# A change to a kernel

A Trainium2 kernel in raw Bass. Each change is traced through the code before it is run; then its result is given, and at the end why.

## The inputs

From the reference program:

~~~python
kernel_name = 'mk_macaron_d1_jaxref_r8_bf0d4b'
_drawn_inputs = setup_inputs
def setup_inputs(seed: int=0):
    np.random.seed(seed)
    _w = jnp.asarray
    def _L0_attn_setup():
        import jax, jax.numpy as jnp
        import numpy as np
        DIM = 128
        HEADS = 16
        HEAD_DIM = 64
        WINDOW = 64
        key = jax.random.key(seed)
        ks = jax.random.split(key, 9)
        s = lambda fan_in: 1.0 / np.sqrt(fan_in)
        x = jax.random.normal(ks[0], (2, 256, DIM), dtype=jnp.float32)
        W1 = jax.random.uniform(ks[1], (DIM, DIM), jnp.float32, -s(DIM), s(DIM))
        b1 = jax.random.uniform(ks[2], (DIM,), jnp.float32, -s(DIM), s(DIM))
        W2 = jax.random.uniform(ks[3], (DIM, DIM), jnp.float32, -s(DIM), s(DIM))
        b2 = jax.random.uniform(ks[4], (DIM,), jnp.float32, -s(DIM), s(DIM))
        Wg = jax.random.uniform(ks[5], (3 * HEADS * HEAD_DIM, DIM), jnp.float32, -s(DIM), s(DIM))
        bg = jax.random.uniform(ks[6], (3 * HEADS * HEAD_DIM,), jnp.float32, -s(DIM), s(DIM))
        Wo = jax.random.uniform(ks[7], (DIM, HEADS * HEAD_DIM), jnp.float32, -s(HEADS * HEAD_DIM), s(HEADS * HEAD_DIM))
        bo = jax.random.uniform(ks[8], (DIM,), jnp.float32, -s(HEADS * HEAD_DIM), s(HEADS * HEAD_DIM))
        return {'x': x, 'W1': W1, 'b1': b1, 'W2': W2, 'b2': b2, 'Wg': Wg, 'bg': bg, 'Wo': Wo, 'bo': bo}
    _L0_attn_in = _L0_attn_setup()
    def _L0_ffn_setup():
        import jax, jax.numpy as jnp
        import numpy as np
        DIM = 128
        HIDDEN = 384
        SCALE = 1.0 / 127.0
        def _dequant(w_int, dtype):
            return w_int.astype(dtype) * jnp.asarray(SCALE, dtype)
        key = jax.random.key(seed)
        k_x, k_g, k_u, k_d = jax.random.split(key, 4)
        x = jax.random.normal(k_x, (4, 256, DIM), dtype=jnp.float32)
        w_gate = jax.random.randint(k_g, (HIDDEN, DIM), -127, 128, dtype=jnp.int32)
        w_up = jax.random.randint(k_u, (HIDDEN, DIM), -127, 128, dtype=jnp.int32)
        w_down = jax.random.randint(k_d, (DIM, HIDDEN), -127, 128, dtype=jnp.int32)
        return {'x': x, 'w_gate': w_gate, 'w_up': w_up, 'w_down': w_down}
    _L0_ffn_in = _L0_ffn_setup()
    _d = {'L0_attn_x': _L0_attn_in['x'], 'L0_attn_W1': _L0_attn_in['W1'], 'L0_attn_b1': _L0_attn_in['b1'], 'L0_attn_W2': _L0_attn_in['W2'], 'L0_attn_b2': _L0_attn_in['b2'], 'L0_attn_Wg': _L0_attn_in['Wg'], 'L0_attn_bg': _L0_attn_in['bg'], 'L0_attn_Wo': _L0_attn_in['Wo'], 'L0_attn_bo': _L0_attn_in['bo'], 'L0_ffn_w_gate': _L0_ffn_in['w_gate'], 'L0_ffn_w_up': _L0_ffn_in['w_up'], 'L0_ffn_w_down': _L0_ffn_in['w_down']}
    _x0 = _d['L0_attn_x']
    _d['L0_attn_x'] = jax.random.normal(jax.random.fold_in(jax.random.key(seed), 1), (4, 1024, 128), dtype=_x0.dtype)
    del _x0
    return _d
def setup_inputs(seed=0):
    import zlib
    import numpy as np
    out = dict(_drawn_inputs(seed))
    spreads = {}
    factors = {'L0_attn_W1': 8.0,
     'L0_attn_b1': 8.0,
     'L0_attn_W2': 8.0,
     'L0_attn_b2': 8.0,
     'L0_attn_Wg': 8.0,
     'L0_attn_bg': 8.0,
     'L0_attn_Wo': 8.0,
     'L0_attn_bo': 8.0}
    for name, (base, spread) in spreads.items():
        noise = np.random.default_rng([zlib.crc32(name.encode()), seed]).standard_normal(out[name].shape)
        drawn = base * np.exp(spread * noise) if base else spread * noise
        out[name] = jnp.asarray(drawn.astype(out[name].dtype))
    for name, factor in factors.items():
        out[name] = (out[name] * factor).astype(out[name].dtype)
    return out
~~~

## The kernel

This version passes the check below. Parts that the changes do not touch are left out, as marked.

~~~python
from contextlib import ExitStack
import concourse.bass as bass
from concourse import mybir
F32 = mybir.dt.float32
F32R = mybir.dt.float32r
BF16 = mybir.dt.bfloat16
I32 = mybir.dt.int32
ALU = mybir.AluOpType
ACT = mybir.ActivationFunctionType
AX = mybir.AxisListType
P = 128
BANK = 512
MASKED = -3.0e38
EPS = 1e-5
class Tally:
    def __init__(self, sem, events, step=1):
        self.sem, self.events, self.step = sem, list(events), step
        self.per_pass = len(self.events) * step
    def after(self, event, turn):
        return (turn + 1) * self.per_pass + (self.events.index(event) + 1) * self.step
    def before(self, event, turn):
        return turn * self.per_pass + (self.events.index(event) + 1) * self.step
def macaron(nc, x, w1t, b1, w2t, b2, wqkvt, bqk, bv, wot, bo, wgatet, wupt, wdownt, out):
    TOK, D = x.shape
    BATCH, N = 4, TOK // 4
    DH, WINDOW = 64, 64
    PAIRS = wot.shape[0] // P
    TURNS = BATCH * PAIRS
    HID = wgatet.shape[1]
    HB = HID // P
    FS = 1.0 / 127.0
    CH = 512
    CHUNKS = TOK // CH
    CT = CH // P
    assert D == P and N == 1024 and CH == BANK
    STEPS = N // P
    at_step = [0, 7, 2, 6, 1, 5, 3, 4]
    width = [min(q * P + P + WINDOW, N) for q in at_step]
    blocks = [-(-w // P) for w in width]
    groups = [-(-2 * n // 4) for n in blocks]
    T_LAG, PV_LAG = 3, 5
    HEADS = "AB"
    SCORE = (0, 2)
    TRANSPOSED = (4, 5)
    ATTEND = 6
    MISC = 7
    ATTEND_AT = {5: 0, 7: 1, 1: 2, 3: 3}
    OUTPUTS = {6: "o0", 0: "o1", 2: "o2", 4: "o3"}
    JOBS = {1: "v0", 2: "v1", 3: "k0", 4: "k1", 5: "q0", 6: "q1"}
    FIRST = {"k0": 4, "k1": 5, "q0": 6, "q1": 3}
    JOB_ORDER = list(JOBS.values())
    T_BANK = {"ln1": 1, "ln2": 7}
    DOWN = 0
    WORK = 7
    def mask_pieces(c):
        lo, hi = at_step[c] * P + WINDOW, width[c]
        cuts = [lo] + [b for b in (BANK,) if lo < b < hi] + [hi]
        return [(a // BANK, a % BANK, a - lo, b - a) for a, b in zip(cuts, cuts[1:])]
    with ExitStack() as ctx:
        def sb(name, shape, dt=F32):
            return ctx.enter_context(nc.sbuf_tensor(name, shape, dt))
        def sem(name):
            return ctx.enter_context(nc.semaphore(name))
# ... lines 64 to 94 left out
        LNS = ["ln1", "ln2"]
# ... lines 96 to 108 left out
        banks = ctx.enter_context(nc.psum_tensor("banks", [P, 8, BANK], F32))
# ... lines 110 to 124 left out
        def phase(name, lns):
            t = Phase()
            T = lambda n, ev, step=1: Tally(sem(f"{name}_{n}"), ev, step)
# ... lines 128 to 142 left out
            t.h = T("h", ["h"])
            return t
        pa, pd = phase("a", LNS), phase("d", LNS[:1])
        T = lambda n, ev, step=1: Tally(sem(n), ev, step)
        by_head = [f"{c}{h}" for c in range(STEPS) for h in HEADS]
        scored = T("scored", by_head)
        maxed = T("maxed", by_head)
        exped = T("exped", by_head)
        inverted = T("inverted", range(STEPS))
        normed = T("normed", by_head)
        turned = T("turned", [(c, g) for c in range(STEPS) for g in range(groups[c])])
        taken = [T("taken_scalar", [(c, g) for c in range(STEPS) for g in range(0, groups[c], 2)]),
                 T("taken_vector", [(c, g) for c in range(STEPS) for g in range(1, groups[c], 2)])]
        attended = T("attended", range(STEPS // 2))
        attn_out = T("attn_out", range(STEPS // 2))
        proj = T("proj", ["k0", "k1", "q0", "q1", "v0", "v1"])
        qk_high = T("qk_high", ["k0", "k1", "q0", "q1"])
        qk_done = T("qk_done", ["k0", "k1", "q0", "q1"])
        v_done = T("v_done", ["v0", "v1"])
        wo_done = T("wo_done", ["o0", "o1", "o2", "o3"])
        wo_added = T("wo_added", ["o0", "o1", "o2", "o3"])
        slots = T("slots", ["h", "w", "q", "b"], 16)
        credits = {
            "sync": [slots],
            "vector": [maxed, inverted, taken[1], v_done, wo_added, qk_done],
            "scalar": [exped, taken[0], attn_out, qk_high],
            "tensor": [scored, turned, attended, proj, wo_done],
            "gpsimd": [normed],
        }
        for t in (pa, pd):
            credits["vector"] += [*t.stat.values(), t.xlo, t.hid, t.x1]
            credits["gpsimd"] += [*t.rstd.values(), t.norm["ln1"], t.biased]
            credits["tensor"] += [*t.tr.values(), t.gu, t.down, t.m1, t.m2]
            credits["scalar"] += [*t.copied.values(), t.silu, t.y1, t.h]
        credits["vector"] += [pa.norm["ln2"]]
        def done(eng, tally, event, t):
            if t >= 0:
                eng.wait_ge(tally.sem, tally.after(event, t))
        def chunk(t):
            return slice(t * CH, (t + 1) * CH)
        def give_credits(eng, name):
            for t in credits[name]:
                eng.sem_inc(t.sem, t.per_pass)
        def half(h):
            return slice(DH * h, DH * h + DH)
        def back(i, c, lag):
            return (i, c - lag) if c >= lag else (i - 1, c - lag + STEPS)
        def two_back(i, c):
            p = c // 2
            return (p - 2, i) if p >= 2 else (p + 2, i - 1)
        def last_pair(i, p):
            return (p - 1, i) if p else (STEPS // 2 - 1, i - 1)
        def job_turn(job, i):
            return i + 1 if job[0] in "kq" else i - 1 if job in ("o1", "o2", "o3") else i
        def runs(job, carry, more):
            return more if job[0] in "kq" else carry or job not in ("o1", "o2", "o3")
        block = ctx.enter_context(nc.Block())
        @block.sync
        def _(sp):
# ... lines 202 to 204 left out
            x_parts = [slice(0, CT), slice(CT, 2 * CT), slice(2 * CT, TOK // P)]
            sp.dma_start(resident[:, x_parts[0], :], x_src[:, x_parts[0], :]).then_inc(x_loaded[0], 16)
            for dst, src in ((iload[:, 0:HID], wgatet), (iload[:, HID:2 * HID], wupt),
                             (iload[:, 2 * HID:3 * HID].rearrange("p (j n) -> p j n", j=HB), wdownt.rearrange("(j p) n -> p j n", p=P))):
                sp.dma_start(dst, src).then_inc(ints_loaded, 16)
            for k in (1, 2):
                sp.dma_start(resident[:, x_parts[k], :], x_src[:, x_parts[k], :]).then_inc(x_loaded[k], 16)
            for dst, src in (
                (w1_sb[:], w1t), (w2_sb[:], w2t), (b1_sb[:], b1), (b2_sb[:], b2),
                (bqk_sb[:], bqk.rearrange("p (g t) -> p g t", t=2)), (bv_sb[:], bv),
                (wo_sb[:], wot.rearrange("(g p) n -> p g n", p=P)), (bo_row[:], bo), (wq_sb[:], wqkvt[:, 0:PAIRS * P]),
            ):
                sp.dma_start(dst, src).then_inc(loaded, 16)
            w_src = wqkvt.rearrange("p (t g n) -> p t g n", t=3, n=P)
            def load_slots(n, r):
                h_at = sp.snap((n // PAIRS) * N) if not isinstance(n, int) else 0
                g_at = sp.snap(n % PAIRS) if not isinstance(n, int) else n
                if not isinstance(n, int):
                    sp.wait_ge(proj.sem, proj.after("v1", n - 2))
                    sp.wait_ge(qk_done.sem, qk_done.after("q1", n - 2))
                if not (isinstance(n, int) and n == 0):
                    sp.wait_ge(slots.sem, slots.after("b", n - 1))
                sp.dma_start(hslot[r][:], h_sb[:, bass.ds(h_at, N)]).then_inc(slots.sem, 16)
                sp.dma_start(wslot[r][:, 1:3, :].unsqueeze(2), w_src[:, 1:3, bass.ds(g_at, 1), :]).then_inc(slots.sem, 16)
                sp.dma_start(wslot[r][:, 0:1, :], wq_sb[:].rearrange("p (g n) -> p g n", n=P)[:, bass.ds(g_at, 1), :]).then_inc(slots.sem, 16)
                sp.dma_start(bslot[r][:].unsqueeze(1), bqk_sb[:, bass.ds(g_at, 1), :]).then_inc(slots.sem, 16)
            sp.wait_ge(bq_scaled, 2)
            sp.wait_ge(pa.h.sem, pa.h.after("h", N // CH - 1))
            load_slots(0, 0)
            load_slots(1, 1)
            sp.wait_ge(pa.h.sem, pa.h.after("h", CHUNKS - 1))
            with sp.Fori(0, TURNS // 2 - 1) as i:
                load_slots(i * 2 + 2, 0)
                load_slots(i * 2 + 3, 1)
            out_dst = out.rearrange("(k p) d -> p k d", p=P)
            with sp.Fori(0, CHUNKS) as t:
                at = sp.snap(t * CT)
                sp.wait_ge(pd.x1.sem, pd.x1.after("x", t))
                sp.dma_start(out_dst[:, bass.ds(at, CT), :], resident[:, bass.ds(at, CT), :]).then_inc(stored, 16)
            sp.wait_ge(stored, 16 * CHUNKS)
        @block.gpsimd
        def _(pool):
# ... lines 247 to 258 left out
            def rstd_of(ph, ln, t):
                done(pool, ph.stat[ln], f"a{CT - 1}", t)
                done(pool, ph.norm[ln], "n3", t - 3)
                pool.sem_inc(idle, 1)
                nc.gpsimd.tensor_scalar(veps[ln][:], mv[ln][t % 3][:, :, 1], EPS, None, ALU.add).then_inc(ph.rstd[ln].sem, 1)
                done(pool, ph.rstd[ln], "e", t)
                nc.gpsimd.tensor_tensor(rstd[ln][t % 3][:], veps[ln][:], mhalf[:], ALU.pow).then_inc(ph.rstd[ln].sem, 1)
            def layernorm(ph, t):
                done(pool, ph.rstd["ln1"], "r", t)
                done(pool, ph.tr["ln1"], "t", t - 2)
                pool.sem_inc(idle, 1)
                for k in range(CT):
                    nc.gpsimd.tensor_scalar(xn["ln1"][t % 2][:, k, :], xres[:, t * CH + k * D:t * CH + (k + 1) * D], mv["ln1"][t % 3][:, k, 0:1],
                                            rstd["ln1"][t % 3][:, k:k + 1], ALU.subtract, ALU.mult).then_inc(ph.norm["ln1"].sem, 1)
            def add_bias(t):
                if t == 0:
                    pool.wait_ge(bo_done, 2)
                done(pool, pa.norm["ln2"], "n3", t)
                here = xres[:, chunk(t)].rearrange("p (k d) -> p k d", d=D)
                nc.gpsimd.tensor_tensor(here, here, bo_all[:].unsqueeze(1).to_broadcast([P, CT, P]), ALU.add).then_inc(pa.biased.sem, 1)
            def feed_forward(ph):
                for t in range(3):
                    rstd_of(ph, "ln1", t)
                    if t < 2:
                        layernorm(ph, t)
                if ph is pa:
                    for c in range(STEPS):
                        if width[c] < blocks[c] * P:
                            for h in range(2):
                                nc.gpsimd.memset(probs[c, h][:, width[c]:], 0.0).then_inc(zeroed, 1)
                for t in range(CHUNKS + 2):
                    if ph is pa and 0 <= t - 2 < CHUNKS:
                        rstd_of(pa, "ln2", t - 2)
                    if t + 2 < CHUNKS:
                        layernorm(ph, t + 2)
                    if ph is pa and 0 <= t - 2 < CHUNKS:
                        add_bias(t - 2)
                    if t + 3 < CHUNKS:
                        rstd_of(ph, "ln1", t + 3)
            feed_forward(pa)
            def normalise(c, i):
                pool.wait_ge(inverted.sem, inverted.after(c, i))
                pool.sem_inc(idle, 1)
                for h in range(2):
                    here = probs[c, h][:, 0:width[c]]
                    nc.gpsimd.tensor_scalar(here, here, recips[:, c, h:h + 1], None, ALU.mult).then_inc(normed.sem, 1)
            with pool.Fori(0, TURNS) as i:
                for c in range(STEPS):
                    normalise(c, i)
            feed_forward(pd)
        @block.scalar
        def _(act):
            give_credits(act, "scalar")
            def queries_keys(name, n, r, bank=MISC):
                kind, j = name[0], int(name[1])
                act.wait_ge(proj.sem, proj.after(name, n))
                nc.scalar.activation((qt if kind == "q" else kt)[r][0][:, j * BANK:(j + 1) * BANK], banks[:, bank, :], ACT.Identity,
                                     bias=bslot[r][:, 0:1] if kind == "q" else bslot[r][:, 1:2]).then_inc(qk_high.sem, 1)
            def copy_transposed(ph, ln, t):
                done(act, ph.tr[ln], "t", t)
                if ln == "ln1":
                    done(act, ph.gu, f"u{HB - 1}", t - 2)
                    nc.scalar.activation(xth[t % 2][:, 0, :], banks[:, T_BANK[ln], :], ACT.Copy).then_inc(ph.copied[ln].sem, 1)
                else:
                    done(act, ph.m1, "m", t - 1)
                    nc.scalar.activation(x2t[:], banks[:, T_BANK[ln], :], ACT.Copy).then_inc(ph.copied[ln].sem, 1)
            def silus(ph, t):
                for j in range(HB):
                    done(act, ph.gu, f"g{j}", t)
                    done(act, ph.hid, f"h{j}", t - 1)
                    nc.scalar.activation(gated[:, j, :], banks[:, 1 + j, :], ACT.Silu, scale=FS).then_inc(ph.silu.sem, 1)
            def inner(t):
                done(act, pa.m1, "m", t)
                done(act, pa.m2, "m", t - 1)
                nc.scalar.activation(y1[:], banks[:, T_BANK["ln2"], :], ACT.Silu, bias=b1_sb[:]).then_inc(pa.y1.sem, 1)
            def hidden_state(t):
                done(act, pa.m2, "m", t)
                nc.scalar.activation(h_sb[:, chunk(t)], banks[:, T_BANK["ln2"], :], ACT.Identity, bias=b2_sb[:]).then_inc(pa.h.sem, 1)
            def feed_forward(ph):
                if ph is pa:
                    copy_transposed(ph, "ln1", 0)
                for t in range(CHUNKS + 3):
                    if t < CHUNKS:
                        silus(ph, t)
                    if ph is pa and t == 0:
                        act.wait_ge(bo_done, 1)
                        nc.scalar.activation(bo_all[:], banks[:, WORK, 0:P], ACT.Copy).then_inc(bo_done, 1)
                    if ph is pa and 0 <= t - 3 < CHUNKS:
                        hidden_state(t - 3)
                    if t + 1 < CHUNKS:
                        copy_transposed(ph, "ln1", t + 1)
                    if ph is pa and 0 <= t - 2 < CHUNKS:
                        if t - 2 == CHUNKS - 1:
                            queries_keys("q0", 0, 0, FIRST["q0"])
                        copy_transposed(pa, "ln2", t - 2)
                        if t - 2 == CHUNKS - 2:
                            queries_keys("k0", 0, 0, FIRST["k0"])
                        if t - 2 == CHUNKS - 1:
                            queries_keys("q1", 0, 0, FIRST["q1"])
                        inner(t - 2)
                        if t - 2 == CHUNKS - 2:
                            queries_keys("k1", 0, 0, FIRST["k1"])
                        if t - 2 == CHUNKS - 1:
                            act.wait_ge(pa.y1.sem, pa.y1.after("y", t - 2))
                            nc.scalar.activation(spare[:], b1_sb[:], ACT.Exp, scale=0.0).then_inc(table, 1)
            feed_forward(pa)
            def exps(c, i):
                act.wait_ge(turned.sem, turned.after((c, groups[c] - 1), i - 1))
                for h in range(2):
                    act.wait_ge(maxed.sem, maxed.after(f"{c}{HEADS[h]}", i))
                    src = banks[:, SCORE[h]:SCORE[h] + 2, :].rearrange("p b n -> p (b n)")[:, 0:width[c]]
                    nc.scalar.activation(probs[c, h][:, 0:width[c]], src, ACT.Exp, bias=negmax[:, c, h:h + 1],
                                         accum_out=sums[:, c, h:h + 1]).then_inc(exped.sem, 1)
            def take(c, g, i):
                act.wait_ge(turned.sem, turned.after((c, g), i))
                act.wait_ge(attended.sem, attended.after(*two_back(i, c)))
                w = min(4, 2 * blocks[c] - 4 * g)
                nc.scalar.activation(probst[c // 2 % 2][:, 4 * g:4 * g + w, c % 2 * P:(c % 2 + 1) * P],
                                     banks[:, TRANSPOSED[g % 2], 0:w * P].rearrange("p (t q) -> p t q", q=P), ACT.Copy).then_inc(taken[0].sem, 1)
            def attention_out(p, i):
                act.wait_ge(attended.sem, attended.after(p, i))
                act.wait_ge(wo_done.sem, wo_done.after(f"o{p}", i - 1))
                nc.scalar.activation(attn[:, p, :], banks[:, ATTEND, 0:2 * P], ACT.Copy).then_inc(attn_out.sem, 1)
            def step(c, i, r, carry=True, more=True):
                ti, tc = back(i, c, T_LAG)
                turning = carry or c >= T_LAG
                if turning:
                    take(tc, 0, ti)
                exps(c, i)
                if turning and groups[tc] > 2:
                    take(tc, 2, ti)
                if c in ATTEND_AT and (carry or c >= PV_LAG):
                    attention_out(ATTEND_AT[c], i if c >= PV_LAG else i - 1)
                job = JOBS.get(c, "none")
                if job[0] in "kq" and runs(job, carry, more):
                    queries_keys(job, job_turn(job, i), 1 - r if job_turn(job, 0) else r)
            for c in range(STEPS):
                step(c, 0, 0, carry=False)
            with act.Fori(0, TURNS // 2 - 1) as i2:
                for c in range(STEPS):
                    step(c, i2 * 2 + 1, 1)
                for c in range(STEPS):
                    step(c, i2 * 2 + 2, 0)
            for c in range(STEPS):
                step(c, TURNS - 1, 1, more=False)
            for c in range(PV_LAG):
                if c < T_LAG:
                    take(c + STEPS - T_LAG, 0, TURNS - 1)
                    if groups[c + STEPS - T_LAG] > 2:
                        take(c + STEPS - T_LAG, 2, TURNS - 1)
                if c == 2:
                    copy_transposed(pd, "ln1", 0)
                if c in ATTEND_AT:
                    attention_out(ATTEND_AT[c], TURNS - 1)
            feed_forward(pd)
        @block.vector
        def _(dve):
            give_credits(dve, "vector")
            nc.vector.memset(ones_row[:], 1.0).then_inc(consts, 1)
            nc.vector.memset(bvx[:], 1.0).then_inc(consts, 1)
            dve.wait_ge(consts, 2)
            def statistics(ph, ln, t):
                done(dve, ph.norm[ln], "n3", t - 3)
                if ln == "ln2":
                    done(dve, ph.x1, "x", t)
                for k in range(CT):
                    nc.vector.bn_stats(stats[ln][t % 2][:, k, :], xres[:, t * CH + k * D:t * CH + (k + 1) * D]).then_inc(ph.stat[ln].sem, 1)
                done(dve, ph.stat[ln], f"s{CT - 1}", t)
                for k in range(CT):
                    nc.vector.bn_aggr(mv[ln][t % 3][:, k, :], stats[ln][t % 2][:, k, :]).then_inc(ph.stat[ln].sem, 1)
            def layernorm2(t):
                done(dve, pa.tr["ln2"], "t", t - 1)
                done(dve, pa.rstd["ln2"], "r", t)
                for k in range(CT):
                    last = nc.vector.tensor_scalar(xn["ln2"][0][:, k, :], xres[:, t * CH + k * D:t * CH + (k + 1) * D], mv["ln2"][t % 3][:, k, 0:1],
                                                   rstd["ln2"][t % 3][:, k:k + 1], ALU.subtract, ALU.mult)
                last.then_inc(pa.norm["ln2"].sem, 1)
            def low(ph, t):
                done(dve, ph.copied["ln1"], "c", t)
                done(dve, ph.gu, f"u{HB - 1}", t - 2)
                nc.vector.tensor_tensor(xth[t % 2][:, 1, :], banks[:, T_BANK["ln1"], :], xth[t % 2][:, 0, :], ALU.subtract).then_inc(ph.xlo.sem, 1)
            def gate(ph, t):
                for j in range(HB):
                    done(dve, ph.silu, f"g{j}", t)
                    done(dve, ph.gu, f"u{j}", t)
                    done(dve, ph.down, "d", t - 2)
                    nc.vector.tensor_tensor(hidden[t % 2][:, j, :], gated[:, j, :], banks[:, 1 + HB + j, :], ALU.mult).then_inc(ph.hid.sem, 1)
            def residual(ph, t):
                done(dve, ph.down, "d", t)
                here = xres[:, chunk(t)]
                nc.vector.scalar_tensor_tensor(out=here, in0=banks[:, DOWN, :], scalar=0.5 * FS * FS, in1=here,
                                               op0=ALU.mult, op1=ALU.add).then_inc(ph.x1.sem, 1)
            def queries_keys_low(name, n, r, bank=MISC):
                kind, j = name[0], int(name[1])
                dve.wait_ge(qk_high.sem, qk_high.after(name, n))
                high, low = (t[:, j * BANK:(j + 1) * BANK] for t in (qt if kind == "q" else kt)[r])
                nc.vector.scalar_tensor_tensor(out=low, in0=banks[:, bank, :], scalar=bslot[r][:, 0:1] if kind == "q" else bslot[r][:, 1:2],
                                               in1=high, op0=ALU.add, op1=ALU.subtract).then_inc(qk_done.sem, 1)
            def feed_forward(ph):
                if ph is pa:
                    for t in range(3):
                        dve.wait_ge(x_loaded[t], 16)
                        statistics(ph, "ln1", t)
                        if t == 0:
                            dve.wait_ge(ints_loaded, 16 * 3)
                            nc.vector.tensor_copy(wff[:], iload[:, 0:2 * HID].rearrange("p (j n) -> p j n", n=P)).then_inc(weights_ready, 1)
                            nc.vector.tensor_copy(wdn[:], iload[:, 2 * HID:3 * HID].rearrange("p (j n) -> p j n", n=P)).then_inc(weights_ready, 1)
                if ph is pa:
                    low(ph, 0)
                    dve.wait_ge(loaded, 16 * 9)
                    for g in range(PAIRS):
                        nc.vector.tensor_scalar(bvx[:, g, :], bvx[:, g, :], bv_sb[:, g:g + 1], None, ALU.mult).then_inc(bvx_ready, 1)
                    nc.vector.tensor_scalar(bqk_sb[:, :, 0], bqk_sb[:, :, 0], DH ** -0.5, None, ALU.mult).then_inc(bq_scaled, 1)
                    nc.vector.tensor_scalar(wq_sb[:], wq_sb[:], DH ** -0.5, None, ALU.mult).then_inc(bq_scaled, 1)
                for t in range(CHUNKS + 2):
                    if t < CHUNKS:
                        gate(ph, t)
                    if ph is pa and 0 <= t - 2 < CHUNKS:
                        layernorm2(t - 2)
                    if t + 1 < CHUNKS:
                        low(ph, t + 1)
                    if t + 3 < CHUNKS:
                        statistics(ph, "ln1", t + 3)
                    if 0 <= t - 1 < CHUNKS:
                        residual(ph, t - 1)
                        if ph is pa:
                            statistics(pa, "ln2", t - 1)
                        if ph is pa and t == CHUNKS:
                            queries_keys_low("k0", 0, 0, FIRST["k0"])
                            queries_keys_low("k1", 0, 0, FIRST["k1"])
            feed_forward(pa)
            def row_max(c, i):
                for h in range(2):
                    dve.wait_ge(scored.sem, scored.after(f"{c}{HEADS[h]}", i))
                    src = banks[:, SCORE[h]:SCORE[h] + 2, :].rearrange("p b n -> p (b n)")[:, 0:width[c]]
                    nc.vector.tensor_reduce(negmax[:, c, h:h + 1], src, AX.X, ALU.max, negate=True).then_inc(maxed.sem, 1)
            def invert(c, i):
                dve.wait_ge(exped.sem, exped.after(f"{c}B", i))
                nc.vector.reciprocal(recips[:, c, :], sums[:, c, :]).then_inc(inverted.sem, 1)
            def take(c, g, i):
                dve.wait_ge(turned.sem, turned.after((c, g), i))
                dve.wait_ge(attended.sem, attended.after(*two_back(i, c)))
                w = min(4, 2 * blocks[c] - 4 * g)
                nc.vector.tensor_copy(probst[c // 2 % 2][:, 4 * g:4 * g + w, c % 2 * P:(c % 2 + 1) * P],
                                      banks[:, TRANSPOSED[g % 2], 0:w * P].rearrange("p (t q) -> p t q", q=P)).then_inc(taken[1].sem, 1)
            def values(name, n, r):
                j = int(name[1])
                dve.wait_ge(proj.sem, proj.after(name, n))
                nc.vector.tensor_copy(vs[r][:, 4 * j:4 * j + 4, :].rearrange("p m d -> p (m d)"), banks[:, MISC, :]).then_inc(v_done.sem, 1)
            def add_output(name, i):
                j = int(name[1])
                first, second = at_step[2 * j:2 * j + 2]
                at = (i // PAIRS) * STEPS + first
                at = at if isinstance(at, int) else dve.snap(at)
                dve.wait_ge(wo_done.sem, wo_done.after(name, i))
                dve.wait_ge(wo_added.sem, wo_added.after(name, i - 1))
                here = xres[:].rearrange("p (k d) -> p k d", d=P)[:, bass.ds(at, 2, step=second - first), :]
                nc.vector.tensor_tensor(here, banks[:, ATTEND, 2 * P:4 * P].rearrange("p (k d) -> p k d", d=P), here, ALU.add).then_inc(wo_added.sem, 1)
            def evict(job, i, r, carry, more):
                if not runs(job, carry, more):
                    return
                if job[0] == "o":
                    if not carry:
                        done(dve, pa.biased, "b", CHUNKS - 1)
                    add_output(job, job_turn(job, i))
                elif job[0] == "v":
                    values(job, i, r)
                else:
                    queries_keys_low(job, job_turn(job, i), 1 - r if job_turn(job, 0) else r)
            def step(c, i, r, carry=True, more=True):
                ti, tc = back(i, c, T_LAG)
                turning = carry or c >= T_LAG
                row_max(c, i)
                if turning and groups[tc] > 1:
                    take(tc, 1, ti)
                job = JOBS.get(c, "none")
                if job[0] == "v":
                    evict(job, i, r, carry, more)
                if turning and groups[tc] > 3:
                    take(tc, 3, ti)
                invert(c, i)
                if c in OUTPUTS:
                    evict(OUTPUTS[c], i, r, carry, more)
                if job[0] in "kq":
                    evict(job, i, r, carry, more)
            queries_keys_low("q0", 0, 0, FIRST["q0"])
            queries_keys_low("q1", 0, 0, FIRST["q1"])
            for c in range(STEPS):
                step(c, 0, 0, carry=False)
            with dve.Fori(0, TURNS // 2 - 1) as i2:
                for c in range(STEPS):
                    step(c, i2 * 2 + 1, 1)
                for c in range(STEPS):
                    step(c, i2 * 2 + 2, 0)
            for c in range(STEPS):
                step(c, TURNS - 1, 1, more=False)
            for t in range(3):
                statistics(pd, "ln1", t)
            for c in range(PV_LAG):
                if c < T_LAG:
                    take(c + STEPS - T_LAG, 1, TURNS - 1)
                    if groups[c + STEPS - T_LAG] > 3:
                        take(c + STEPS - T_LAG, 3, TURNS - 1)
                if c == 3:
                    low(pd, 0)
                if c in OUTPUTS:
                    add_output(OUTPUTS[c], TURNS - 1)
            dve.wait_ge(wo_added.sem, wo_added.after("o3", TURNS - 1))
            feed_forward(pd)
        @block.tensor
        def _(pe):
            give_credits(pe, "tensor")
            mm = nc.tensor.matmul
            def transposed(ph, ln, t):
                if ln == "ln1":
                    done(pe, ph.norm[ln], "n3", t)
                    done(pe, ph.silu, "g0", t - 1)
                    src = xn[ln][t % 2]
                else:
                    done(pe, ph.norm[ln], "n3", t)
                    done(pe, pa.h, "h", t - 1)
                    src = xn[ln][0]
                for k in range(CT):
                    last = nc.tensor.transpose(banks[:, T_BANK[ln], k * P:(k + 1) * P], src[:, k, :], ident[:])
                last.then_inc(ph.tr[ln].sem, 1)
            def gate_up(ph, t):
                done(pe, ph.xlo, "l", t)
                for j in range(2 * HB):
                    if j < HB:
                        done(pe, ph.silu, f"g{j}", t - 1)
                    else:
                        done(pe, ph.hid, f"h{j - HB}", t - 1)
                    if ph is pd and t == 0 and 1 + j == ATTEND:
                        pe.wait_ge(wo_added.sem, wo_added.after("o3", TURNS - 1))
                    mm(banks[:, 1 + j, :], wff[:, j, :], xth[t % 2][:, 0, :], start=True, stop=False)
                    mm(banks[:, 1 + j, :], wff[:, j, :], xth[t % 2][:, 1, :], start=False, stop=True).then_inc(ph.gu.sem, 1)
            def down(ph, t):
                done(pe, ph.hid, f"h{HB - 1}", t)
                done(pe, ph.x1, "x", t - 1)
                for k in range(CT):
                    for j in range(HB):
                        last = mm(banks[:, DOWN, k * P:(k + 1) * P], hidden[t % 2][:, j, k * P:(k + 1) * P], wdn[:, j, :],
                                  start=(j == 0), stop=(j == HB - 1))
                    if k == 1 and ph is pa and 0 <= t - 1 < CHUNKS:
                        transposed(pa, "ln2", t - 1)
                last.then_inc(ph.down.sem, 1)
            def inner(t):
                done(pe, pa.copied["ln2"], "c", t)
                mm(banks[:, T_BANK["ln2"], :], w1_sb[:], x2t[:], start=True, stop=True).then_inc(pa.m1.sem, 1)
            def outer(t):
                done(pe, pa.y1, "y", t)
                mm(banks[:, T_BANK["ln2"], :], w2_sb[:], y1[:], start=True, stop=True).then_inc(pa.m2.sem, 1)
            def project(name, n, r, bank=MISC):
                kind, j = name[0], int(name[1])
                if name == "k0":
                    pe.wait_ge(slots.sem, slots.after("b", n))
                w = wslot[r][:, "qkv".index(kind), :]
                bank = banks[:, bank, :]
                if kind != "v":
                    last = mm(bank, w, hslot[r][:, j * BANK:(j + 1) * BANK], start=True, stop=True)
                else:
                    for m in range(4):
                        toks = slice((4 * j + m) * P, (4 * j + m + 1) * P)
                        last = mm(bank[:, m * P:(m + 1) * P], hslot[r][:, toks], w, start=True, stop=True)
                last.then_inc(proj.sem, 1)
            def feed_forward(ph):
                if ph is pa:
                    transposed(ph, "ln1", 0)
                    pe.wait_ge(weights_ready, 2)
                for t in range(CHUNKS + 3):
                    if t < CHUNKS:
                        gate_up(ph, t)
                    if ph is pa and t == 0:
                        pe.wait_ge(loaded, 16 * 9)
                        pe.wait_ge(consts, 2)
                        pe.wait_ge(bvx_ready, PAIRS)
                        for g in range(PAIRS):
                            mm(banks[:, WORK, 0:P], bvx[:, g, :], wo_sb[:, g, :], start=(g == 0), stop=False)
                        mm(banks[:, WORK, 0:P], ones_row[:], bo_row[:], start=False, stop=True).then_inc(bo_done, 1)
                    if ph is pa and t == 2:
                        pe.wait_ge(bo_done, 2)
                    if ph is pa and 0 <= t - 3 < CHUNKS:
                        outer(t - 3)
                    if t + 1 < CHUNKS:
                        transposed(ph, "ln1", t + 1)
                    if 0 <= t - 1 < CHUNKS:
                        down(ph, t - 1)
                        if ph is pa and t == CHUNKS:
                            project("k0", 0, 0, FIRST["k0"])
                    elif ph is pa and 0 <= t - 2 < CHUNKS:
                        project("q0", 0, 0, FIRST["q0"])
                        transposed(pa, "ln2", t - 2)
                        project("q1", 0, 0, FIRST["q1"])
                    if ph is pa and 0 <= t - 2 < CHUNKS:
                        inner(t - 2)
                    if ph is pa and t == CHUNKS:
                        project("k1", 0, 0, FIRST["k1"])
            pe.wait_ge(gp_const, 6)
            feed_forward(pa)
            def misc_read(job, n):
                if job[0] in "kq":
                    pe.wait_ge(qk_done.sem, qk_done.after(job, n))
                else:
                    pe.wait_ge(v_done.sem, v_done.after(job, n))
            def output(name, i):
                j = int(name[1])
                g_at = (i % PAIRS) * P
                g_at = g_at if isinstance(g_at, int) else pe.snap(g_at)
                pe.wait_ge(attn_out.sem, attn_out.after(j, i))
                w = wo_sb[:].rearrange("p g n -> p (g n)")[:, bass.ds(g_at, P)]
                for b in range(2):
                    last = mm(banks[:, ATTEND, (2 + b) * P:(3 + b) * P], attn[:, j, b * P:(b + 1) * P], w, start=True, stop=True)
                last.then_inc(wo_done.sem, 1)
            def masks(c, i):
                pe.wait_ge(exped.sem, exped.after(*(lambda t, s: (f"{s}B", t))(*back(i, c, 1))))
                for h in range(2):
                    for b, col, m0, w in mask_pieces(c):
                        mm(banks[:, SCORE[h] + b, col:col + w], ident16[:], mask16[:, m0:m0 + w], start=True, stop=False, skip_group_check=True)
            def score(c, i, r):
                masked = {b for b, _, _, _ in mask_pieces(c)}
                if c < 2:
                    pe.wait_ge(qk_done.sem, qk_done.after(("q0", "q1")[c], i))
                edges = list(range(0, width[c], BANK)) + [width[c]]
                for b, (a, z) in enumerate(zip(edges, edges[1:])):
                    terms = ((0, 0), (0, 1), (1, 0))
                    for n, (sq, sk) in enumerate(terms):
                        for h in range(2):
                            last = mm(banks[:, SCORE[h] + b, 0:z - a], qt[r][sq][half(h), at_step[c] * P:(at_step[c] + 1) * P], kt[r][sk][half(h), a:z],
                                      start=n == 0 and b not in masked, stop=n == 2, skip_group_check=True)
                            if z == width[c] and n == 2:
                                last.then_inc(scored.sem, 1)
            def turn(c, g, i):
                pe.wait_ge(normed.sem, normed.after(f"{c}B", i))
                if g >= 2:
                    pe.wait_ge(taken[g % 2].sem, taken[g % 2].after((c, g - 2), i))
                else:
                    n, s = back(i, c, 1)
                    if groups[s] <= g % 2:
                        n, s = back(i, c, 2)
                    k = max(k for k in range(groups[s]) if k % 2 == g % 2)
                    pe.wait_ge(taken[g % 2].sem, taken[g % 2].after((s, k), n))
                for t in range(4 * g, min(4 * g + 4, 2 * blocks[c])):
                    kb, h = t // 2, t % 2
                    last = nc.tensor.transpose(banks[:, TRANSPOSED[g % 2], (t - 4 * g) * P:(t - 4 * g + 1) * P],
                                               probs[c, h][:, kb * P:(kb + 1) * P], ident[:])
                last.then_inc(turned.sem, 1)
            def attend(p, i, r):
                if p == 0:
                    pe.wait_ge(v_done.sem, v_done.after("v1", i))
                pe.wait_ge(attn_out.sem, attn_out.after(*last_pair(i, p)))
                q, t = last_pair(i, p)
                pe.wait_ge(wo_added.sem, wo_added.after(f"o{q}", t))
                c0, c1 = 2 * p, 2 * p + 1
                for e in range(2):
                    pe.wait_ge(taken[e].sem, taken[e].after((c1, max(k for k in range(groups[c1]) if k % 2 == e)), i))
                for kb in range(blocks[c1]):
                    q = slice(0 if kb < blocks[c0] else P, 2 * P)
                    for h in range(2):
                        last = mm(banks[half(h), ATTEND, q], vs[r][:, kb, half(h)], probst[p % 2][:, 2 * kb + h, q],
                                  start=(kb == 0), stop=(kb == blocks[c1] - 1), skip_group_check=True)
                last.then_inc(attended.sem, 1)
            def turns_of(c, i, gs):
                for g in gs:
                    if g < groups[c]:
                        turn(c, g, i)
            def step(c, i, r, carry=True, more=True, final=False):
                ti, tc = back(i, c, T_LAG)
                turning = carry or c >= T_LAG
                attending = c in ATTEND_AT and (carry or c >= PV_LAG)
                score(c, i, r)
                if turning:
                    turns_of(tc, ti, (0, 1))
                job = JOBS.get(c, "none")
                if c in JOBS and runs(job, carry, more):
                    k = JOB_ORDER.index(job)
                    name, t = (JOB_ORDER[k - 1], i) if k else (JOB_ORDER[-1], i - 1)
                    misc_read(name, job_turn(name, t))
                    if not carry and k == 0:
                        done(pe, pa.h, "h", CHUNKS - 1)
                    project(job, job_turn(job, i), 1 - r if job_turn(job, 0) else r)
                if attending:
                    attend(ATTEND_AT[c], *((i, r) if c >= PV_LAG else (i - 1, 1 - r)))
                if c in OUTPUTS and runs(OUTPUTS[c], carry, more):
                    output(OUTPUTS[c], job_turn(OUTPUTS[c], i))
                if turning:
                    turns_of(tc, ti, (2, 3))
                if not (final and c == STEPS - 1):
                    n, s = (i, c + 1) if c + 1 < STEPS else (i + 1, 0)
                    masks(s, n)
            pe.wait_ge(pa.x1.sem, pa.x1.after("x", CHUNKS - 1))
# ... lines 749 to 759 left out
            for c in range(PV_LAG):
# ... lines 761 to 766 left out
                if c == 2:
                    pe.wait_ge(exped.sem, exped.after(f"{STEPS - 1}B", TURNS - 1))
                    transposed(pd, "ln1", 0)
            feed_forward(pd)
def kernel(L0_attn_x, L0_attn_W1, L0_attn_b1, L0_attn_W2, L0_attn_b2, L0_attn_Wg, L0_attn_bg, L0_attn_Wo, L0_attn_bo,
# ... lines 772 to 788 left out
    for name, a in arrays.items():
        feed[f"in_{name}"] = np.ascontiguousarray(a)
        args.append(nc.dram_tensor(f"in_{name}", a.shape, mybir.dt.from_np(a.dtype), kind="ExternalInput").ap())
    out = nc.dram_tensor("y", arrays["x"].shape, F32, kind="ExternalOutput").ap()
# ... lines 793 to 796 left out
~~~

## The check

Each version is built for the chip and then run in the instruction-level simulator with its race detector on. The run must end, and the outputs must be finite and agree with the reference within bounds. A version can fail by a data race, a semaphore race, a deadlock, NaN or inf, wrong values, a read of memory that it has not written, or a refusal by the build. The simulator fills memory that was never written with NaN and refuses most reads of bytes that still belong to an earlier tile. The race detector takes semaphore waits and drains, with what follows from them, as order. Queue order serves between TensorE's matmuls and transposes, except in the row-tile case below; on another engine it does not order a compute instruction's write after an earlier compute instruction's read, whatever the distance. It also counts as data races, when nothing orders them, two engines on one PSUM bank and 32-partition quadrant, reads included; two matmuls from different row tiles of one tiling mode into one bank and quadrant; and two Pool instructions in which different Q7 cores both read or both write the same 16 partitions, the cores being counted from each operand's start partition. A wait on an engine's compute instruction covers its earlier compute instructions. Most reads of SBUF or PSUM bytes last written under another tensor's name are refused, padding included.

## Change 1, to the kernel above

~~~diff
--- before.py
+++ after.py
@@ -46,7 +46,7 @@
     MISC = 7
     ATTEND_AT = {5: 0, 7: 1, 1: 2, 3: 3}
     OUTPUTS = {6: "o0", 0: "o1", 2: "o2", 4: "o3"}
-    JOBS = {1: "v0", 2: "v1", 3: "k0", 4: "k1", 5: "q0", 6: "q1"}
+    JOBS = {1: "v0", 2: "k0", 3: "v1", 4: "k1", 5: "q0", 6: "q1"}
     FIRST = {"k0": 4, "k1": 5, "q0": 6, "q1": 3}
     JOB_ORDER = list(JOBS.values())
     T_BANK = {"ln1": 1, "ln2": 7}
@@ -151,11 +151,14 @@
         inverted = T("inverted", range(STEPS))
         normed = T("normed", by_head)
         turned = T("turned", [(c, g) for c in range(STEPS) for g in range(groups[c])])
-        taken = [T("taken_scalar", [(c, g) for c in range(STEPS) for g in range(0, groups[c], 2)]),
-                 T("taken_vector", [(c, g) for c in range(STEPS) for g in range(1, groups[c], 2)])]
+        all_groups = [(c, g) for c in range(STEPS) for g in range(groups[c])]
+        def taker(c, g):
+            return int(g == 2) if c % 2 else g % 2
+        taken = [T(f"taken_{name}", [cg for cg in all_groups if taker(*cg) == e]) for e, name in enumerate(("scalar", "vector"))]
         attended = T("attended", range(STEPS // 2))
         attn_out = T("attn_out", range(STEPS // 2))
-        proj = T("proj", ["k0", "k1", "q0", "q1", "v0", "v1"])
+        proj_qk = T("proj_qk", ["k0", "k1", "q0", "q1"])
+        proj_v = T("proj_v", ["v0", "v1"])
         qk_high = T("qk_high", ["k0", "k1", "q0", "q1"])
         qk_done = T("qk_done", ["k0", "k1", "q0", "q1"])
         v_done = T("v_done", ["v0", "v1"])
@@ -166,7 +169,7 @@
             "sync": [slots],
             "vector": [maxed, inverted, taken[1], v_done, wo_added, qk_done],
             "scalar": [exped, taken[0], attn_out, qk_high],
-            "tensor": [scored, turned, attended, proj, wo_done],
+            "tensor": [scored, turned, attended, proj_qk, proj_v, wo_done],
             "gpsimd": [normed],
         }
         for t in (pa, pd):
@@ -220,7 +223,7 @@
                 h_at = sp.snap((n // PAIRS) * N) if not isinstance(n, int) else 0
                 g_at = sp.snap(n % PAIRS) if not isinstance(n, int) else n
                 if not isinstance(n, int):
-                    sp.wait_ge(proj.sem, proj.after("v1", n - 2))
+                    sp.wait_ge(proj_v.sem, proj_v.after("v1", n - 2))
                     sp.wait_ge(qk_done.sem, qk_done.after("q1", n - 2))
                 if not (isinstance(n, int) and n == 0):
                     sp.wait_ge(slots.sem, slots.after("b", n - 1))
@@ -311,7 +314,7 @@
             give_credits(act, "scalar")
             def queries_keys(name, n, r, bank=MISC):
                 kind, j = name[0], int(name[1])
-                act.wait_ge(proj.sem, proj.after(name, n))
+                act.wait_ge(proj_qk.sem, proj_qk.after(name, n))
                 nc.scalar.activation((qt if kind == "q" else kt)[r][0][:, j * BANK:(j + 1) * BANK], banks[:, bank, :], ACT.Identity,
                                      bias=bslot[r][:, 0:1] if kind == "q" else bslot[r][:, 1:2]).then_inc(qk_high.sem, 1)
             def copy_transposed(ph, ln, t):
@@ -382,16 +385,23 @@
             def step(c, i, r, carry=True, more=True):
                 ti, tc = back(i, c, T_LAG)
                 turning = carry or c >= T_LAG
-                if turning:
-                    take(tc, 0, ti)
+                mine = [g for g in range(groups[tc]) if turning and taker(tc, g) == 0]
+                for g in mine:
+                    if g < 2:
+                        take(tc, g, ti)
                 exps(c, i)
-                if turning and groups[tc] > 2:
-                    take(tc, 2, ti)
                 if c in ATTEND_AT and (carry or c >= PV_LAG):
+                    for g in mine:
+                        if g >= 2:
+                            take(tc, g, ti)
                     attention_out(ATTEND_AT[c], i if c >= PV_LAG else i - 1)
                 job = JOBS.get(c, "none")
                 if job[0] in "kq" and runs(job, carry, more):
                     queries_keys(job, job_turn(job, i), 1 - r if job_turn(job, 0) else r)
+                if c not in ATTEND_AT or not (carry or c >= PV_LAG):
+                    for g in mine:
+                        if g >= 2:
+                            take(tc, g, ti)
             for c in range(STEPS):
                 step(c, 0, 0, carry=False)
             with act.Fori(0, TURNS // 2 - 1) as i2:
@@ -403,9 +413,9 @@
                 step(c, TURNS - 1, 1, more=False)
             for c in range(PV_LAG):
                 if c < T_LAG:
-                    take(c + STEPS - T_LAG, 0, TURNS - 1)
-                    if groups[c + STEPS - T_LAG] > 2:
-                        take(c + STEPS - T_LAG, 2, TURNS - 1)
+                    for g in range(groups[c + STEPS - T_LAG]):
+                        if taker(c + STEPS - T_LAG, g) == 0:
+                            take(c + STEPS - T_LAG, g, TURNS - 1)
                 if c == 2:
                     copy_transposed(pd, "ln1", 0)
                 if c in ATTEND_AT:
@@ -503,7 +513,7 @@
                                       banks[:, TRANSPOSED[g % 2], 0:w * P].rearrange("p (t q) -> p t q", q=P)).then_inc(taken[1].sem, 1)
             def values(name, n, r):
                 j = int(name[1])
-                dve.wait_ge(proj.sem, proj.after(name, n))
+                dve.wait_ge(proj_v.sem, proj_v.after(name, n))
                 nc.vector.tensor_copy(vs[r][:, 4 * j:4 * j + 4, :].rearrange("p m d -> p (m d)"), banks[:, MISC, :]).then_inc(v_done.sem, 1)
             def add_output(name, i):
                 j = int(name[1])
@@ -529,13 +539,12 @@
                 ti, tc = back(i, c, T_LAG)
                 turning = carry or c >= T_LAG
                 row_max(c, i)
-                if turning and groups[tc] > 1:
-                    take(tc, 1, ti)
+                for g in range(groups[tc]):
+                    if turning and taker(tc, g) == 1:
+                        take(tc, g, ti)
                 job = JOBS.get(c, "none")
                 if job[0] == "v":
                     evict(job, i, r, carry, more)
-                if turning and groups[tc] > 3:
-                    take(tc, 3, ti)
                 invert(c, i)
                 if c in OUTPUTS:
                     evict(OUTPUTS[c], i, r, carry, more)
@@ -556,9 +565,9 @@
                 statistics(pd, "ln1", t)
             for c in range(PV_LAG):
                 if c < T_LAG:
-                    take(c + STEPS - T_LAG, 1, TURNS - 1)
-                    if groups[c + STEPS - T_LAG] > 3:
-                        take(c + STEPS - T_LAG, 3, TURNS - 1)
+                    for g in range(groups[c + STEPS - T_LAG]):
+                        if taker(c + STEPS - T_LAG, g) == 1:
+                            take(c + STEPS - T_LAG, g, TURNS - 1)
                 if c == 3:
                     low(pd, 0)
                 if c in OUTPUTS:
@@ -620,7 +629,7 @@
                     for m in range(4):
                         toks = slice((4 * j + m) * P, (4 * j + m + 1) * P)
                         last = mm(bank[:, m * P:(m + 1) * P], hslot[r][:, toks], w, start=True, stop=True)
-                last.then_inc(proj.sem, 1)
+                last.then_inc((proj_v if kind == "v" else proj_qk).sem, 1)
             def feed_forward(ph):
                 if ph is pa:
                     transposed(ph, "ln1", 0)
@@ -689,14 +698,11 @@
                                 last.then_inc(scored.sem, 1)
             def turn(c, g, i):
                 pe.wait_ge(normed.sem, normed.after(f"{c}B", i))
-                if g >= 2:
-                    pe.wait_ge(taken[g % 2].sem, taken[g % 2].after((c, g - 2), i))
-                else:
-                    n, s = back(i, c, 1)
-                    if groups[s] <= g % 2:
-                        n, s = back(i, c, 2)
-                    k = max(k for k in range(groups[s]) if k % 2 == g % 2)
-                    pe.wait_ge(taken[g % 2].sem, taken[g % 2].after((s, k), n))
+                n, s, k = i, c, g - 2
+                while k < 0:
+                    n, s = back(n, s, 1)
+                    k = max((k for k in range(groups[s]) if k % 2 == g % 2), default=-1)
+                pe.wait_ge(taken[taker(s, k)].sem, taken[taker(s, k)].after((s, k), n))
                 for t in range(4 * g, min(4 * g + 4, 2 * blocks[c])):
                     kb, h = t // 2, t % 2
                     last = nc.tensor.transpose(banks[:, TRANSPOSED[g % 2], (t - 4 * g) * P:(t - 4 * g + 1) * P],
@@ -710,7 +716,7 @@
                 pe.wait_ge(wo_added.sem, wo_added.after(f"o{q}", t))
                 c0, c1 = 2 * p, 2 * p + 1
                 for e in range(2):
-                    pe.wait_ge(taken[e].sem, taken[e].after((c1, max(k for k in range(groups[c1]) if k % 2 == e)), i))
+                    pe.wait_ge(taken[e].sem, taken[e].after((c1, max(k for k in range(groups[c1]) if taker(c1, k) == e)), i))
                 for kb in range(blocks[c1]):
                     q = slice(0 if kb < blocks[c0] else P, 2 * P)
                     for h in range(2):
~~~

### Trace

1. The hunks, in order.
 - `JOBS`: swaps v1 and k0, so `JOB_ORDER` becomes v0, k0, v1, k1, q0, q1 (MISC bank 7).
 - `taken`: events are split by a new `taker(c, g)` instead of by parity (banks 4 and 5, `probst`).
 - `proj` is split into `proj_qk` and `proj_v`; the credits list follows.
 - `load_slots` waits on `proj_v`; `queries_keys` on `proj_qk`; `values` on `proj_v`.
 - Scalar `step` and tail: takes are chosen by `taker`, and those with g >= 2 move around `attention_out` and the job.
 - Vector `step` and tail: all its takes come before the v eviction.
 - `project` increments the tally of its kind.
 - `turn` searches back for the previous user of its bank; `attend` picks the last group by `taker`.

2. Shapes. `wot` has HEADS*HEAD_DIM = 1024 rows, so PAIRS = 8 and TURNS = 32. `at_step` gives widths 192, 1024, 448, 960, 320, 832, 576, 704, blocks 2, 8, 4, 8, 3, 7, 5, 6, and groups 1, 4, 2, 4, 2, 4, 3, 3.
 For odd c, vector takes g 2 and scalar takes the rest. For even c, scalar takes g 0 and 2, vector takes g 1.
 taken[0] has 16 events: (0,0), (1,0), (1,1), (1,3), (2,0), (3,0), (3,1), (3,3), (4,0), (5,0), (5,1), (5,3), (6,0), (6,2), (7,0), (7,1). taken[1] has 7: (1,2), (2,1), (3,2), (4,1), (5,2), (6,1), (7,2). Together 23, the sum of the groups.

3. Do the increments come in tally order? Scalar runs g < 2 and then g >= 2 of one tc per step, so (5,0), (5,1), (5,3), then (6,0), (6,2), and so on. Vector iterates g upward. Both match their lists, and each semaphore has one incrementing engine besides its credits. Credits of 16 and 7 come from `t.per_pass`, each on the engine that later increments. For `proj_qk` the order k0, k1, q0, q1 holds in the prologue (k0 and k1 at t == CHUNKS, q0 and q1 at CHUNKS + 1) and in steps 2, 4, 5, 6. `proj_v` runs v0, v1.

4. Can a transpose overwrite a bank still being read? `turn(5,2)` starts with k = 0 and waits taken[0] for (5,0), the last use of bank 4. `turn(5,3)` waits (5,1). `turn(1,1)` finds no odd group in c 0, goes on to (7, i-1), whose odd group is 1, and waits (7,1). On the first turn that is turn -1, which the credits satisfy. Each wait names the engine that really read, so scalar and vector never hold one bank together: a transposition and its wait stand between them. `while k < 0` ends this closed.

5. Does `attend` see every take? For c1 = 1, 3, 5 it waits (c1,3) on taken[0] and (c1,2) on taken[1]; for c1 = 7, (7,1) and (7,2). Earlier events of both semaphores cover c0. Reuse of `probst` is still held by `two_back` in both `take` functions.

6. Do the moved takes make a cycle in the steady state?
 - Step 0, tc 5: PE runs turns 0 and 1, output o1, then turns 2 and 3. Vector's take (5,2) precedes invert(0). o1 needs attn_out of pair 1 from step 7 before. No cycle.
 - Step 1, tc 6: PE projects v0, attends pair 2, then turns (6,2), which needs only (6,0). Scalar takes (6,2) after `exps(1)` and then evicts pair 2. PE waits on neither before that turn.
 - Step 2, tc 7: k0 waits v_done v0 from vector's step 1; `turn(7,2)` follows and vector takes it.
 - Step 4, tc 1: k1 waits v_done v1 from step 3; o3 needs scalar's step 3; then (1,2) and (1,3). Scalar evicts k1 before its take (1,3), and PE projected k1 earlier.
 - Step 6, tc 3: q1 waits q0 of step 5, o0 the attn_out of step 5. The same pattern closes.

7. Does the earlier k0 overwrite anything live? At step 2 it targets `kt[1 - r]`, last read by the scores of turn i-1. Those precede the k0 matmul on PE, and scalar waits on `proj_qk`; the Trainium skill's tensor engine page states that matmuls start and end in program order. The slot reload waits `proj_v.after("v1", n - 2)`, still the last PE read of that slot, and qk_done q1 covers the bias reads.

8. Next the MISC handover in PE's `step`:
 `name, t = (JOB_ORDER[k - 1], i) if k else (JOB_ORDER[-1], i - 1)`
 `misc_read(name, job_turn(name, t))`
 At c = 3 the job is v1 with k = 2, so name is now "k0" and job_turn gives i + 1. On turn 0 this waits qk_done k0 of turn 1, which vector's step 2 gives. On turn 15 it waits k0 of turn 16, given likewise.

9. What happens on turn 31? Scalar and vector run it with `more=False`. `runs("k0", carry, more)` returns `more`, so k0 is evicted by neither engine there. For v1, `runs` returns `carry or job not in (...)`, which is true, so PE enters the block. `misc_read` is not guarded by whether the earlier job ran. It executes `pe.wait_ge(qk_done.sem, qk_done.after("k0", 32))`.
 The threshold is 33 * 4 + 1 = 133. The increments are 4 credits, 4 from the prologue (turn 0), and 4 in each of turns 0 to 30, or 124: 132 in all. No other line increments `qk_done`.
 In the order before the change v1 followed v0, whose v_done does arrive on turn 31, and the job after v1 was k0, which is skipped on that turn.

10. PE's calls of `step` are left out (part of 749 to 759). If PE had `more=True` on turn 31, k0 would be projected for turn 32 and wait slots b of turn 32. `load_slots` ends at n = 30 + 1 = 31, so PE would stop there too. Either way PE stops on the last turn.

11. Who is left waiting? With PE stuck before v1, vector blocks in `values("v1", 31, 1)` after `row_max(3)`. Scalar passes `exps(3)` and blocks on pair 3's attention output, sync waits for `pd.x1`, and nobody can raise qk_done to 133.

12. The remaining places (taker, turn, the proj split, slots) close as shown. The one certain fault is the unguarded handover from k0 to v1 on turn 31, where PE waits for 133 on a semaphore that ends at 132. No race was found earlier, so the forecast is a hang on every schedule.

Verdict before the run: it deadlocks (chance of passing: 2 in 100).

### Result

The version deadlocked.

~~~text
DeadlockException: Deadlock detected!
simulate(): machine quiescent with 25 timeline(s) still parked — deadlock:
  The program has branches, so an instruction said to be still to come may never run.
  Core 0: PE is stuck at I-4393 (Matmult, kernel.py:631): qk_done (Sem165) is 132 and must be >= 133. Everything found on this core that adds to it has run; DVE I-2357 (TensorScalarPtr, kernel.py:465) is the last in program order.
  Core 0: SP is stuck at I-5022 (FusedRegOps, just before kernel.py:246): d_x1 (Sem146) is 1 and must be >= 2. DVE I-2552 (TensorScalarPtr, 
~~~

## Trying a fix

Step 9 of the trace found this fault: PE's stuck Matmult is the projection of v1 on turn 31, held by `misc_read` for k0 of turn 32. The message's qk_done of 132 against 133 is that step's arithmetic; the cut SP line, `d_x1` at 1, follows from it.

~~~diff
--- before.py
+++ after.py
@@ -738,4 +738,6 @@
                 if c in JOBS and runs(job, carry, more):
                     k = JOB_ORDER.index(job)
+                    while k and not runs(JOB_ORDER[k - 1], carry, more):
+                        k -= 1
                     name, t = (JOB_ORDER[k - 1], i) if k else (JOB_ORDER[-1], i - 1)
                     misc_read(name, job_turn(name, t))
~~~

On turn 31 the loop passes over k0, so v1 waits for v0's `v_done` of the same turn, the true last read of bank 7. Every other handover keeps its event, and `k == 0` still means v0 alone. The risk is in the tail, which the hang hid: its takes follow `taker`, and PE's order there rests on left-out lines. The printed takes and waits for the last three steps close, so a pass is likely. Chance of passing: 91 in 100.

The patched version passed the check.

The run confirms that the version ends and agrees with the reference; the tail that the hang had hidden, which rests partly on left-out lines, passed as well. It was not run on a chip. The patch cures the fault: v1 on turn 31 waits for v0, the last read of bank 7 on that turn. The other handovers keep their events, and neither an overlap nor any part of the change is given up.

## Why change 1 failed

A wait above the total of all increments is never met; this follows from the code's counts. Before the change the same unguarded handover line was safe, because each job that ran followed one that also ran: v1 followed v0, and the k and q jobs after it are skipped together on the last turn. A chip would hang as well; the Trainium skill's page on debugging hangs lists unsatisfiable semaphore waits among the usual causes.

The trace in hindsight. Step 9 decided it, and the recount agrees with it. One word fails in step 6: turn (6,2) "needs only (6,0)". `turn` also waits `normed` for 6B, a wait already met at turn (6,0); the conclusion stands. Step 7 gives the slot reload's wait as the changed code has it, `proj_v.after("v1", n - 2)`, and what the step concludes about that wait holds. Step 10 rested on the left-out calls of PE's `step`. The result settles it: PE stopped on `qk_done` at the value matmul, so it had not stopped in a k0 projection on `slots`. The message also bears out step 11 for sync. The closings of the taker, bank and slot steps agree with the code; the patched version, with the same lines, passed.

To carry over. When jobs sharing one bank are reordered and some are skipped on some turns, evaluate each handover wait on those turns: compare its threshold with the increments that the semaphore can still receive while the waiting engine stands there.
